# Attention pass: weighted sum split by head half, accumulator evacuation moved into the next pair, and engine orders and initial values adjusted to match

A Trainium2 kernel in raw Bass, reviewed for correctness before it was run.

## The reference

~~~python
import numpy as np
import jax
import jax.numpy as jnp
def _softmax(x, axis=-1):
    return jax.nn.softmax(x, axis=axis)
def _gelu(x):
    return jax.nn.gelu(x, approximate=True)
def _silu(x):
    return jax.nn.silu(x)
def _sigmoid(x):
    return jax.nn.sigmoid(x)
def _layernorm(x, axis=-1, eps=1e-05):
    m = jnp.mean(x, axis=axis, keepdims=True)
    v = jnp.var(x, axis=axis, keepdims=True)
    return (x - m) / jnp.sqrt(v + eps)
def _scatter_add(tgt, idx, src, axis=0):
    return tgt.at[idx].add(src)
def _segment_sum(src, seg, n):
    return jax.ops.segment_sum(src, seg, n)
kernel_name = 'mk_xattn_ffn_d1_seqx_r8_6ff82c'
def setup_inputs(seed: int=0):
    np.random.seed(seed)
    _w = jnp.asarray
    def _rec_inputs():
        import jax
        import jax.numpy as jnp
        _rk = jax.random.key(seed)
        x = -0.0002928 + 1 * jax.random.normal(jax.random.fold_in(_rk, 1), (16, 256, 128), jnp.float32)
        _lenS = 256 - jax.random.randint(jax.random.fold_in(_rk, 7), (16,), 0, max(1, 256 // 4) + 1, jnp.int32)
        _lenS2 = 1601 - jax.random.randint(jax.random.fold_in(_rk, 8), (16,), 0, max(1, 1601 // 4) + 1, jnp.int32)
        _ctx_1024P = jax.random.normal(jax.random.fold_in(_rk, 11), (16, 16, 128), jnp.float32)
        _ctx_1024c = jax.random.dirichlet(jax.random.fold_in(_rk, 511), 0.3 * jnp.ones((16,), jnp.float32), (16, 1601))
        _ctx_1024t = jnp.einsum('bsk,bkd->bsd', _ctx_1024c, _ctx_1024P)
        _ctx_1024t = _ctx_1024t * jax.lax.rsqrt(jnp.mean(jnp.square(_ctx_1024t)) + 1e-12) * 0.953939
        ctx_1024 = -1.39393e-06 + 0.999914 * (_ctx_1024t + 0.3 * jax.random.normal(jax.random.fold_in(_rk, 611), (16, 1601, 128), jnp.float32))
        return (x, ctx_1024)
    x, ctx_1024 = _rec_inputs()
    def _L0_xattn_setup():
        import jax, jax.numpy as jnp
        import numpy as np
        DIM = 128
        NUM_HEAD = 16
        DIM_HEAD = DIM // NUM_HEAD
        key = jax.random.key(seed)
        ks = jax.random.split(key, 11)
        B, S = (2, 256)
        s = 1.0 / np.sqrt(DIM)
        return {'query': jax.random.normal(ks[0], (B, S, DIM), jnp.float32), 'key': jax.random.normal(ks[1], (B, S, DIM), jnp.float32), 'value': jax.random.normal(ks[2], (B, S, DIM), jnp.float32), 'wq': jax.random.normal(ks[3], (DIM, DIM), jnp.float32) * s, 'bq': jax.random.normal(ks[4], (DIM,), jnp.float32) * s, 'wk': jax.random.normal(ks[5], (DIM, DIM), jnp.float32) * s, 'bk': jax.random.normal(ks[6], (DIM,), jnp.float32) * s, 'wv': jax.random.normal(ks[7], (DIM, DIM), jnp.float32) * s, 'bv': jax.random.normal(ks[8], (DIM,), jnp.float32) * s, 'wo': jax.random.normal(ks[9], (DIM, DIM), jnp.float32) * s, 'bo': jax.random.normal(ks[10], (DIM,), jnp.float32) * s}
    _L0_xattn_all = _L0_xattn_setup()
    _L0_xattn_in = {k: v for k, v in _L0_xattn_all.items() if k in ('wq', 'bq', 'wk', 'bk', 'wv', 'bv', 'wo', 'bo')}
    del _L0_xattn_all
    def _L0_ffn_setup():
        import jax, jax.numpy as jnp
        import numpy as np
        E = 32
        H = 128
        I = 64
        G = 8
        TKG = 4
        TOPK = 8
        NSH = 2
        SCALE = 2.5
        key = jax.random.key(seed)
        ks = jax.random.split(key, 10)
        s = 0.02
        return {'hidden_states': jax.random.normal(ks[0], (2, 128, H), jnp.float32), 'gate_w': jax.random.normal(ks[1], (E, H), jnp.float32) * s, 'gate_bias': jax.random.normal(ks[2], (E,), jnp.float32) * s, 'w_gate': jax.random.normal(ks[3], (E, I, H), jnp.float32) * s, 'w_up': jax.random.normal(ks[4], (E, I, H), jnp.float32) * s, 'w_down': jax.random.normal(ks[5], (E, H, I), jnp.float32) * s, 'sh_gate': jax.random.normal(ks[6], (I * NSH, H), jnp.float32) * s, 'sh_up': jax.random.normal(ks[7], (I * NSH, H), jnp.float32) * s, 'sh_down': jax.random.normal(ks[8], (H, I * NSH), jnp.float32) * s}
    _L0_ffn_all = _L0_ffn_setup()
    _L0_ffn_in = {k: v for k, v in _L0_ffn_all.items() if k in ('gate_w', 'gate_bias', 'w_gate', 'w_up', 'w_down', 'sh_gate', 'sh_up', 'sh_down')}
    del _L0_ffn_all
    return {'x': x, 'ctx_1024': ctx_1024, 'L0_xattn_wq': _L0_xattn_in['wq'], 'L0_xattn_bq': _L0_xattn_in['bq'], 'L0_xattn_wk': _L0_xattn_in['wk'], 'L0_xattn_bk': _L0_xattn_in['bk'], 'L0_xattn_wv': _L0_xattn_in['wv'], 'L0_xattn_bv': _L0_xattn_in['bv'], 'L0_xattn_wo': _L0_xattn_in['wo'], 'L0_xattn_bo': _L0_xattn_in['bo'], 'L0_ffn_gate_w': _L0_ffn_in['gate_w'], 'L0_ffn_gate_bias': _L0_ffn_in['gate_bias'], 'L0_ffn_w_gate': _L0_ffn_in['w_gate'], 'L0_ffn_w_up': _L0_ffn_in['w_up'], 'L0_ffn_w_down': _L0_ffn_in['w_down'], 'L0_ffn_sh_gate': _L0_ffn_in['sh_gate'], 'L0_ffn_sh_up': _L0_ffn_in['sh_up'], 'L0_ffn_sh_down': _L0_ffn_in['sh_down']}
def reference(x, ctx_1024, L0_xattn_wq, L0_xattn_bq, L0_xattn_wk, L0_xattn_bk, L0_xattn_wv, L0_xattn_bv, L0_xattn_wo, L0_xattn_bo, L0_ffn_gate_w, L0_ffn_gate_bias, L0_ffn_w_gate, L0_ffn_w_up, L0_ffn_w_down, L0_ffn_sh_gate, L0_ffn_sh_up, L0_ffn_sh_down):
    import jax
    import jax.numpy as jnp
    def _L0_xattn_ref(query, key, value, wq, bq, wk, bk, wv, bv, wo, bo):
        import jax, jax.numpy as jnp
        import numpy as np
        DIM = 128
        NUM_HEAD = 16
        DIM_HEAD = DIM // NUM_HEAD
        B, S, _ = query.shape
        def proj(x, w, b):
            y = x @ w.T + b
            return y.reshape(B, -1, NUM_HEAD, DIM_HEAD).transpose(0, 2, 1, 3)
        Q = proj(query, wq, bq).astype(jnp.float32)
        K = proj(key, wk, bk).astype(jnp.float32)
        V = proj(value, wv, bv).astype(jnp.float32)
        energy = jnp.einsum('bhqd,bhkd->bhqk', Q, K) / np.sqrt(DIM_HEAD).astype(np.float32)
        attn = jax.nn.softmax(energy, axis=-1)
        out = jnp.einsum('bhqk,bhkd->bhqd', attn, V)
        out = out.transpose(0, 2, 1, 3).reshape(B, S, DIM)
        return out @ wo.T + bo
    def _L0_ffn_ref(hidden_states, gate_w, gate_bias, w_gate, w_up, w_down, sh_gate, sh_up, sh_down):
        import jax, jax.numpy as jnp
        import numpy as np
        E = 32
        H = 128
        I = 64
        G = 8
        TKG = 4
        TOPK = 8
        NSH = 2
        SCALE = 2.5
        B, S, Hd = hidden_states.shape
        h = hidden_states.reshape(-1, Hd)
        logits = h.astype(jnp.float32) @ gate_w.T
        scores = jax.nn.sigmoid(logits)
        sc = scores + gate_bias
        grp = sc.reshape(-1, G, E // G)
        group_scores = jax.lax.top_k(grp, 2)[0].sum(-1)
        gidx = jax.lax.top_k(group_scores, TKG)[1]
        gmask = jnp.sum(jax.nn.one_hot(gidx, G, dtype=sc.dtype), axis=1)
        smask = jnp.repeat(gmask, E // G, axis=1)
        masked = jnp.where(smask > 0, sc, jnp.zeros_like(sc))
        tki = jax.lax.top_k(masked, TOPK)[1]
        tkw = jnp.take_along_axis(scores, tki, axis=1)
        tkw = tkw / (tkw.sum(-1, keepdims=True) + 1e-20)
        tkw = tkw * SCALE
        combine = (jax.nn.one_hot(tki, E, dtype=tkw.dtype) * tkw[..., None]).sum(1)
        g = jax.nn.silu(jnp.einsum('th,eih->tei', h, w_gate))
        u = jnp.einsum('th,eih->tei', h, w_up)
        routed = jnp.einsum('tei,ehi->th', g * u * combine[:, :, None], w_down)
        sg = jax.nn.silu(h @ sh_gate.T)
        shared = sg * (h @ sh_up.T) @ sh_down.T
        return (routed + shared).reshape(B, S, Hd)
    x = x + _L0_xattn_ref(_layernorm(x, axis=-1), ctx_1024, ctx_1024, L0_xattn_wq, L0_xattn_bq, L0_xattn_wk, L0_xattn_bk, L0_xattn_wv, L0_xattn_bv, L0_xattn_wo, L0_xattn_bo)
    x = x + _L0_ffn_ref(_layernorm(x, axis=-1), L0_ffn_gate_w, L0_ffn_gate_bias, L0_ffn_w_gate, L0_ffn_w_up, L0_ffn_w_down, L0_ffn_sh_gate, L0_ffn_sh_up, L0_ffn_sh_down)
    return x
_drawn_inputs = setup_inputs
def setup_inputs(seed=0):
    import zlib
    import numpy as np
    out = dict(_drawn_inputs(seed))
    spreads = {}
    factors = {'L0_xattn_bq': 3.131,
     'L0_xattn_bk': 8.0,
     'L0_ffn_gate_w': 8.0,
     'L0_ffn_gate_bias': 8.0,
     'L0_ffn_w_gate': 8.0,
     'L0_ffn_w_up': 8.0,
     'L0_ffn_w_down': 8.0,
     'L0_ffn_sh_gate': 8.0,
     'L0_ffn_sh_up': 8.0,
     'L0_ffn_sh_down': 8.0}
    for name, (base, spread) in spreads.items():
        noise = np.random.default_rng([zlib.crc32(name.encode()), seed]).standard_normal(out[name].shape)
        drawn = base * np.exp(spread * noise) if base else spread * noise
        out[name] = jnp.asarray(drawn.astype(out[name].dtype))
    for name, factor in factors.items():
        out[name] = (out[name] * factor).astype(out[name].dtype)
    return out
~~~

## The kernel before

This version passed the check below.

Parts that the change does not touch are left out, as marked.

~~~python
from contextlib import ExitStack
import numpy as np
import concourse.bass as bass
from concourse import mybir
F32 = mybir.dt.float32
BF16 = mybir.dt.bfloat16
ALU = mybir.AluOpType
ACT = mybir.ActivationFunctionType
AX = mybir.AxisListType
P = 128
B, SQ, D = 16, 256, 128
SK = 1601
NH, DH = 16, 8
QB = SQ // P
NC = (SK + P - 1) // P
LAST = SK - (NC - 1) * P
PAIRS = NH // 2
NPAIR = B * PAIRS
COPIES_K = (0, 0, 0, 1, 1, 2)
COPIES_Q = (0, 1, 2, 0, 1, 0)
NCOPY = len(COPIES_K)
ROWS = NCOPY * DH
VW = 32
NE, NI, TOPK, TOPG, NG = 32, 64, 8, 4, 8
EPJ = P // NI
UNITS = NE // EPJ
TB = 512
TT = TB // P
NBLK = B * SQ // TB
EPS = 1e-5
SCALE = 2.5
QSCALE = float(1.0 / np.sqrt(np.float32(DH)))
BANK = 512
REPLACED = -3.3e38
UNMATCHED = -3.0e38
SLOTS = 4
KEYS_OF = ((0, 401), (401, 400), (801, 400), (1201, 400))
QUARTERS = len(KEYS_OF)
ALL = UNITS + 1
PIECES = NPAIR // SLOTS - 1
PIECE = -(-3 * ALL * P // PIECES)
F32R = mybir.dt.float32r
class Steps:
# ... lines 44 to 50 left out
    def wait_apart(self, passed):
        self.wait()
        self.eng.sem_inc(passed, 1)
def project(nc, io, ke, qe, ve, kx, qx, qm):
    with ExitStack() as ctx:
        sb = lambda name, shape, dt=F32: ctx.enter_context(nc.sbuf_tensor(name, shape, dt))
        sem = lambda name: ctx.enter_context(nc.semaphore(name))
# ... lines 58 to 66 left out
        kp = sb("kp", [P, 2, 3, SK], BF16)
        qf, qr = sb("qf", [P, 2, SQ]), sb("qr", [P, 2, SQ])
        qp = sb("qp", [P, 2, 3, SQ], BF16)
        vs = sb("vs", [P, 2, PAIRS, NC, VW])
        st, mv = sb("st", [P, 2, QB, 6]), sb("mv", [P, 2, QB, 2])
        rs, rr = sb("rs", [P, 2, QB]), sb("rr", [P, 2, QB])
        xn, xt = sb("xn", [P, 2, QB, D]), sb("xt", [P, 2, SQ])
        ps = ctx.enter_context(nc.psum_tensor("ps1", [P, 8 * BANK], F32))
        k_ps = ps[:, 0:SK]
        v_ps = [ps[:, (4 + n) * BANK:(5 + n) * BANK].rearrange("p (c n) -> p c n", c=4) for n in range(2)]
        q_ps = ps[:, 6 * BANK:6 * BANK + SQ]
        t_ps = ps[:, 7 * BANK:7 * BANK + SQ]
        const_in, const_ready = sem("const_in"), sem("const_ready")
        ctx_in, x_in = two("ctx_in"), two("x_in")
        stored = two("stored")
# ... lines 82 to 90 left out
        GROUPS = [range(g, min(g + 4, NC)) for g in range(0, NC, 4)]
        NG4 = len(GROUPS)
        CONSTS = 16 * 7
        STORES = 16 * (2 * NCOPY + 1)
        @block.gpsimd
        def _(pool):
            for s in range(2):
                pool.sem_inc(stored[s], 16)
            for s in range(2):
                nc.gpsimd.memset(vs[:, s], 0.0).then_inc(const_ready, 1)
            nc.gpsimd.memset(eps[:], EPS).then_inc(const_ready, 1)
            pool.wait_ge(const_ready, 3)
            for s in range(2):
                for h in range(2):
                    nc.gpsimd.memset(vs[:, s, :, :, 9 * h + 8:9 * h + 9], 1.0).then_inc(const_ready, 1)
            with pool.Fori(0, B // 2) as i:
                for s in range(2):
                    n = 2 * i + s
                    pool.wait_ge(k_middle, n + 1)
                    nc.gpsimd.tensor_tensor(kp[:, s, 2], kr[:, s], kp[:, s, 1], ALU.subtract).then_inc(k_split, 1)
        @block.sync
        def _(sp):
# ... lines 113 to 126 left out
            def batch(i, s, last=False):
                b = 2 * i + s
                if not last:
                    sp.wait_ge(v_done, NG4 * b + 1)
                    load_ctx(b + 1, 1 - s)
                if not last and not (type(b) is int and b + 2 >= B):
                    sp.wait_ge(x_normed, b + 1)
                    load_x(b + 2, s)
# ... lines 135 to 151 left out
        def _(pe):
            pe.wait_ge(const_in, CONSTS)
            pe.sem_inc(v_done, 1)
            with pe.Fori(0, B // 2) as i:
                for s in range(2):
# ... lines 157 to 179 left out
        def _(act):
            act.wait_ge(const_in, CONSTS)
            act.wait_ge(const_ready, 7)
            act.sem_inc(q_whole, 1)
            nc.scalar.mul(bqk[:, 2:3], bqk[:, 0:1], QSCALE).then_inc(const_ready, 1)
            act.wait_ge(const_ready, 8)
            def deviation(n, s):
                act.wait_ge(var_ready, n + 1)
                nc.scalar.activation(rs[:, s], mv[:, s, :, 1], ACT.Sqrt, bias=eps[:]).then_inc(std_ready, 1)
            def batch(i, s, last=False):
# ... lines 190 to 193 left out
                act.wait_ge(x_turned, n + 1)
                nc.scalar.copy(xt[:, s], t_ps).then_inc(xt_ready, 1)
                act.wait_ge(k_rest, n + 2)
                nc.scalar.copy(kp[:, s, 1], kr[:, s]).then_inc(k_middle, 1)
                if not last:
                    deviation(n + 1, 1 - s)
                act.wait_ge(q_done, n + 1)
                nc.scalar.activation(qf[:, s], q_ps, ACT.Identity, bias=bqk[:, 2:3], scale=QSCALE).then_inc(q_whole, 1)
                act.wait_ge(q_whole, n + 2)
                nc.scalar.copy(qp[:, s, 0], qf[:, s]).then_inc(q_high, 1)
                act.wait_ge(q_rest, n + 1)
                nc.scalar.copy(qp[:, s, 1], qr[:, s]).then_inc(q_middle, 1)
            deviation(0, 0)
            with act.Fori(0, B // 2 - 1) as i:
# ... lines 208 to 212 left out
        def _(dve):
            dve.sem_inc(k_rest, 1)
            dve.sem_inc(v_ready, 2)
            PER = QB + 1
            step = Steps(dve, dve_step)
            def norm_a(n, s, uses):
                step.base, step.n = PER * n, 0
                dve.wait_ge(x_in[s], 16 * (uses + 1))
                for t in range(QB):
                    step.mark(nc.vector.bn_stats(st[:, s, t], xin[:, s, t]))
# ... lines 223 to 227 left out
                dve.wait_ge(std_ready, n + 1)
                step.mark(nc.vector.reciprocal(rr[:, s], rs[:, s]))
                step.wait()
                for t in range(QB):
                    last = nc.vector.tensor_scalar(xn[:, s, t], xin[:, s, t], mv[:, s, t, 0:1], rr[:, s, t:t + 1], ALU.subtract, ALU.mult)
                last.then_inc(x_normed, 1)
            def values(n, s, g):
                dve.wait_ge(v_done, NG4 * n + g + 2)
                chunks = GROUPS[g]
                w = P if g < NG4 - 1 else LAST
                for h in range(2):
                    out = vs[0:w, s, :, chunks[0]:chunks[-1] + 1, 9 * h:9 * h + DH].rearrange("p n c d -> p c n d")
                    src = v_ps[g % 2][0:w, 0:len(chunks)].rearrange("p c (n h d) -> p c n h d", h=2, d=DH)[:, :, :, h]
                    bias = bv[0:w].rearrange("p (n h d) -> p n h d", h=2, d=DH)[:, :, h].unsqueeze(1).broadcast_to([w, len(chunks), PAIRS, DH])
                    ins = nc.vector.tensor_tensor(out, src, bias, ALU.add)
                ins.then_inc(v_ready, 1)
            def batch(i, s, last=False):
                n = 2 * i + s
                dve.wait_ge(stored[s], STORES * i + 16)
                values(n, s, 0)
                values(n, s, 1)
                dve.wait_ge(k_high, n + 1)
                nc.vector.scalar_tensor_tensor(kr[:, s], k_ps, bqk[:, 1:2], kp[:, s, 0], ALU.add, ALU.subtract).then_inc(k_rest, 1)
                if not last:
                    norm_a(n + 1, 1 - s, i + s)
                values(n, s, 2)
                values(n, s, 3)
                dve.wait_ge(q_high, n + 1)
                nc.vector.tensor_tensor(qr[:, s], qf[:, s], qp[:, s, 0], ALU.subtract).then_inc(q_rest, 1)
                if not last:
                    norm_b(n + 1, 1 - s)
                dve.wait_ge(q_middle, n + 1)
                nc.vector.tensor_tensor(qp[:, s, 2], qr[:, s], qp[:, s, 1], ALU.subtract).then_inc(q_split, 1)
            norm_a(0, 0, 0)
            norm_b(0, 0)
            for s in range(SLOTS):
                nc.vector.memset(kx[s][:], 1.0)
                nc.vector.memset(qx[s][:], 0.0)
                nc.vector.memset(qm[s][:], 0.0)
            dve.wait_ge(const_in, CONSTS)
            dve.wait_ge(const_ready, 8)
            with dve.Fori(0, B // 2 - 1) as i:
                for s in range(2):
                    batch(i, s)
            for s in range(2):
                batch(B // 2 - 1, s, last=s == 1)
def attend(nc, io, ke, qe, ve, kx, qx, qm, att, wh, wl):
    with ExitStack() as ctx:
        sb = lambda name, shape, dt=F32: ctx.enter_context(nc.sbuf_tensor(name, shape, dt))
        sem = lambda name: ctx.enter_context(nc.semaphore(name))
        slots = lambda name: [sem(f"{name}{s}") for s in range(SLOTS)]
        ident = sb("ident2", [P, P])
        identb = sb("identb2", [P, P], BF16)
        pick = sb("pick", [P, 2 * (DH + 1)])
        vx = [sb(f"vx{s}", [P, NC * VW]) for s in range(SLOTS)]
        prob = [sb(f"prob{s}", [P, NC, 2 * SQ]) for s in range(2)]
        part_max = sb("part_max", [P, 2, 4, QUARTERS])
        neg, neg_rest = sb("neg", [P, 2, 4]), sb("neg_rest", [P, 2, 4])
        neg_parts = sb("neg_parts", [P, 2, 4, 3], BF16)
        neg_rows = [sb(f"neg_rows{s}", [3, 4 * P], BF16) for s in range(2)]
        ev = [sb(f"ev{s}", [P, 2 * SQ]) for s in range(2)]
        rsum = sb("rsum", [P, 2, 4])
        w_all = sb("w_all", [P, PIECES * PIECE])
        ps = ctx.enter_context(nc.psum_tensor("ps2", [P, 8 * BANK], F32))
        s_ps = [ps[:, n * BANK:(n + 1) * BANK] for n in range(3)]
        m_ps = [ps[:, n * BANK:(n + 1) * BANK] for n in range(3, 6)]
        o_ps = ps[:, 6 * BANK:7 * BANK]
        w_ps = ps[:, 7 * BANK:7 * BANK + 4 * (DH + 1)]
        t_ps = ps[:, 7 * BANK + 128:7 * BANK + 128 + 4 * P // 2].bitcast(BF16)[0:3]
        const_in, const_ready = sem("const_in2"), sem("const_ready2")
        w_in = sem("w_in")
        loaded, pair_done, neg_stored = slots("loaded"), slots("pair_done"), slots("neg_stored")
        max_scored, max_reduced = sem("max_scored"), sem("max_reduced")
        neg_ready, neg_split = sem("neg_ready"), sem("neg_split")
        neg_turned, neg_copied = sem("neg_turned"), sem("neg_copied")
        scored, exped = sem("scored"), sem("exped")
        evacuated, picked, normalised = sem("evacuated"), sem("picked"), sem("normalised")
        pool_step, dve_step, passed = sem("pool_step2"), sem("dve_step2"), sem("passed2")
        block = ctx.enter_context(nc.Block())
        MU = 4 * QUARTERS
        BODY = SLOTS * NC
        LOOPS = NPAIR // SLOTS - 1
        def of(i, t):
            return SLOTS * i + t, t % SLOTS, i + t // SLOTS
        def ring(x, body):
            return x % 3, x - 3 if x >= 3 else max(y for y in range(body) if y % 3 == x) - body
        @block.gpsimd
        def _(pool):
            nc.gpsimd.memset(ev[1][:], 1.0).then_inc(const_ready, 1)
            nc.gpsimd.memset(w_all[:, 3 * ALL * P:], 0.0).then_inc(const_ready, 1)
            pool.wait_ge(const_in, 32)
            nc.gpsimd.tensor_copy(identb[:], ident[:]).then_inc(const_ready, 1)
            def split(i, t, step):
                n, _, _ = of(i, t)
                a = t % 2
                pool.wait_ge(neg_ready, n + 1)
                pool.sem_inc(passed, 1)
                step.mark(nc.gpsimd.tensor_copy(neg_parts[:, a, :, 0], neg[:, a]))
                step.wait()
                step.mark(nc.gpsimd.tensor_tensor(neg_rest[:, a], neg[:, a], neg_parts[:, a, :, 0], ALU.subtract))
                step.wait_apart(passed)
                step.mark(nc.gpsimd.tensor_copy(neg_parts[:, a, :, 1], neg_rest[:, a]))
                step.wait()
                nc.gpsimd.tensor_tensor(neg_parts[:, a, :, 2], neg_rest[:, a], neg_parts[:, a, :, 1], ALU.subtract).then_inc(neg_split, 1)
            first = Steps(pool, pool_step)
            split(0, 0, first)
            split(0, 1, first)
            PER = 3 * SLOTS + 1
            pool.wait_ge(w_in, 16 * 6)
            pool.wait_ge(const_ready, 2)
            with pool.Fori(0, LOOPS) as i:
                step = Steps(pool, pool_step, 6 + PER * i)
                for t in range(SLOTS):
                    split(i, t + 2, step)
                    if t == 0:
                        at = bass.ds(i * PIECE, PIECE)
                        step.mark(nc.gpsimd.tensor_copy(wh[:, at], w_all[:, at]))
                    if t == 1:
                        step.wait()
                        nc.gpsimd.tensor_tensor(wl[:, at], w_all[:, at], wh[:, at].bitcast(F32), ALU.subtract)
            i = LOOPS
            step = Steps(pool, pool_step, 6 + PER * i)
            for t in range(SLOTS - 2):
                split(i, t + 2, step)
        @block.sync
        def _(sp):
            sp.dma_start(ident[:], io["ident"]).then_inc(const_in, 16)
            sp.dma_start(pick[:], io["pick"]).then_inc(const_in, 16)
            kep = ke.rearrange("b (n h r) c k -> (b n) h (r c) k", h=2, r=DH)
            qep = qe.rearrange("b (n h r) c q -> (b n) h (r c) q", h=2, r=DH)
            vep = ve.rearrange("b n p w -> (b n) p w")
            def load(i, t):
                n, s, uses = of(i, t)
                at = bass.ds(n, 1)
                sp.wait_ge(pair_done[s], uses + 1)
                for h in range(2):
                    rows, cols = slice(64 * h, 64 * h + ROWS), slice(SQ * h, SQ * h + SQ)
                    sp.dma_start(qm[s][rows, cols], qep[at, h].rearrange("a r q -> (a r) q")).then_inc(loaded[s], 16)
                    sp.dma_start(kx[s][rows, :], kep[at, h].rearrange("a r k -> (a r) k")).then_inc(loaded[s], 16)
                    sp.dma_start(qx[s][rows, cols], qep[at, h].rearrange("a r q -> (a r) q")).then_inc(loaded[s], 16)
                sp.dma_start(vx[s][:], vep[at].rearrange("a p w -> (a p) w")).then_inc(loaded[s], 16)
            def store_neg(i, t):
                n, s, uses = of(i, t)
                sp.wait_ge(neg_copied, n + 1)
                for h in range(2):
                    sp.dma_start(qx[s][64 * h + ROWS:64 * h + ROWS + 3, SQ * h:SQ * h + SQ],
                                 neg_rows[t % 2][:, SQ * h:SQ * h + SQ]).then_inc(neg_stored[s], 16)
            for t in range(3):
                load(0, t)
            for k, (name, shared) in enumerate((("w_gateT", "sh_gateT"), ("w_upT", "sh_upT"), ("w_downT", "sh_downT"))):
                sp.dma_start(w_all[:, k * ALL * P:(k * ALL + UNITS) * P], io[name]).then_inc(w_in, 16)
                sp.dma_start(w_all[:, (k * ALL + UNITS) * P:(k + 1) * ALL * P], io[shared]).then_inc(w_in, 16)
            store_neg(0, 0)
            with sp.Fori(0, LOOPS) as i:
                for t in range(SLOTS):
                    store_neg(i, t + 1)
                    load(i, t + 3)
            i = LOOPS
            store_neg(i, 1)
            load(i, 3)
            for t in range(1, SLOTS - 1):
                store_neg(i, t + 1)
        @block.tensor
        def _(pe):
            for s in range(SLOTS):
                pe.sem_inc(pair_done[s], 1)
            pe.wait_ge(const_in, 32)
            pe.wait_ge(const_ready, 3)
            def max_unit(i, t, u, prologue=False):
                n, s, uses = of(i, t)
                x = MU * (t if prologue else t - 2) + u
                bank, before = ring(x + (MU * (SLOTS - 2) if prologue else 0), MU * SLOTS)
                if u == 0:
                    pe.wait_ge(loaded[s], 16 * 7 * (uses + 1))
                if not prologue:
                    pe.wait_ge(max_reduced, 2 * MU + MU * SLOTS * i + before + 1)
                elif x >= 3:
                    pe.wait_ge(max_reduced, x - 2)
                a, w = KEYS_OF[u % QUARTERS]
                q = u // QUARTERS
                nc.tensor.matmul(m_ps[bank][:, 0:w], qm[s][:, q * P:(q + 1) * P], kx[s][:, a:a + w],
                                 start=True, stop=True).then_inc(max_scored, 1)
            def turn_neg(i, t):
                n, _, _ = of(i, t)
                pe.wait_ge(neg_split, n + 1)
                for u in range(4):
                    last = nc.tensor.transpose(t_ps[:, u * P:(u + 1) * P], neg_parts[:, t % 2, u], identb[:])
                last.then_inc(neg_turned, 1)
            def score(i, t, c):
                n, s, uses = of(i, t)
                bank, before = ring(NC * t + c, BODY)
                if c == 0:
                    pe.wait_ge(neg_stored[s], 16 * 2 * (uses + 1))
                pe.wait_ge(exped, BODY * i + before + 1 + 3)
                w = P if c < NC - 1 else LAST
                nc.tensor.matmul(s_ps[bank][0:w, :], kx[s][:, c * P:c * P + w], qx[s][:, :], start=True, stop=True).then_inc(scored, 1)
            def weigh(i, t, g):
                n, s, uses = of(i, t)
                if g == 0:
                    pe.wait_ge(evacuated, n + 1)
                for j in range(4):
                    c = min(4 * g + j, NC - 1)
                    if c < NC - 1 or j == 0:
                        pe.wait_ge(exped, BODY * i + NC * t + c + 1 + 3)
                    w, cols = (P, slice(0, 2 * SQ)) if c < NC - 1 else (LAST, slice(j * P, (j + 1) * P))
                    last = nc.tensor.matmul(o_ps[32 * j:32 * j + VW, cols], vx[s][0:w, c * VW:(c + 1) * VW], prob[t % 2][0:w, c, cols],
                                            start=g == 0, stop=c == NC - 1, skip_group_check=True)
                if g == 3:
                    last.then_inc(pair_done[s], 1)
            def pick_out(i, t):
                n, _, _ = of(i, t)
                pe.wait_ge(evacuated, n + 1)
                pe.wait_ge(normalised, n + 1)
                for u in range(4):
                    h = u // 2
                    last = nc.tensor.matmul(w_ps[:, u * (DH + 1):(u + 1) * (DH + 1)], ev[(t - 1) % 2][:, u * P:(u + 1) * P],
                                            pick[:, h * (DH + 1):(h + 1) * (DH + 1)], start=True, stop=True)
                last.then_inc(picked, 1)
            ORDER = "SMSMSMOSMSMSMTWSMSMSMSMWSMSMSMMMMWW"
            def pair(i, t, turn=True, ahead=True):
                n, _, _ = of(i, t)
                c = u = g = 0
                for what in ORDER:
                    if what == "S":
                        score(i, t, c)
                        c += 1
                    elif what == "M":
                        if ahead:
                            max_unit(i, t + 2, u)
                        u += 1
                    elif what == "W":
                        weigh(i, t, g)
                        g += 1
                    elif what == "O":
                        pe.wait_ge(neg_copied, n + 1)
                        pick_out(i, t)
                    elif turn:
                        pe.wait_ge(normalised, n + 2)
                        turn_neg(i, t + 1)
                assert (c, u, g) == (NC, MU, 4)
            for t in range(2):
                for u in range(MU):
                    max_unit(0, t, u, prologue=True)
            turn_neg(0, 0)
            with pe.Fori(0, LOOPS) as i:
                for t in range(SLOTS):
                    pair(i, t)
            i = LOOPS
            for t in range(SLOTS):
                pair(i, t, turn=t + 1 < SLOTS, ahead=t + 2 < SLOTS)
            pick_out(i, SLOTS)
        @block.scalar
        def _(act):
            act.wait_ge(const_ready, 3)
            act.sem_inc(exped, 3)
            act.sem_inc(evacuated, 1)
            def copy_neg(i, t):
                n, _, _ = of(i, t)
                act.wait_ge(neg_turned, n + 1)
                nc.scalar.copy(neg_rows[t % 2][:], t_ps).then_inc(neg_copied, 1)
            def pair(i, t, turn=True):
                n, s, uses = of(i, t)
                for c in range(NC):
                    act.wait_ge(scored, NC * n + c + 1)
                    w = P if c < NC - 1 else LAST
                    bank, _ = ring(NC * t + c, BODY)
                    nc.scalar.activation(prob[t % 2][0:w, c], s_ps[bank][0:w, :], ACT.Exp).then_inc(exped, 1)
                    if c == 6 and turn:
                        copy_neg(i, t + 1)
                act.wait_ge(pair_done[s], uses + 2)
                nc.scalar.copy(ev[t % 2][:], o_ps).then_inc(evacuated, 1)
            copy_neg(0, 0)
            with act.Fori(0, LOOPS) as i:
                for t in range(SLOTS):
                    pair(i, t)
            i = LOOPS
            for t in range(SLOTS):
                pair(i, t, turn=t + 1 < SLOTS)
        @block.vector
        def _(dve):
            dve.sem_inc(normalised, 1)
            def reduce_unit(i, t, u, prologue=False):
                n, _, _ = of(i, t)
                x = MU * (t + SLOTS - 2 if prologue else t - 2) + u
                bank, _ = ring(x, MU * SLOTS)
                q, k = u // QUARTERS, u % QUARTERS
                dve.wait_ge(max_scored, MU * n + u + 1)
                nc.vector.tensor_reduce(part_max[:, t % 2, q, k:k + 1], m_ps[bank][:, 0:KEYS_OF[k][1]],
                                        AX.X, ALU.max).then_inc(max_reduced, 1)
            def negate(i, t):
                n, _, _ = of(i, t)
                dve.wait_ge(max_reduced, MU * (n + 1))
                nc.vector.tensor_reduce(neg[:, t % 2], part_max[:, t % 2], AX.X, ALU.max, negate=True).then_inc(neg_ready, 1)
            def normalise(i, t, step):
                n, _, _ = of(i, t)
                dve.wait_ge(picked, n + 1)
                out = w_ps.rearrange("p (u r) -> p u r", u=4)
                step.mark(nc.vector.reciprocal(rsum[:, t % 2].unsqueeze(2), out[:, :, DH:DH + 1]))
                step.wait()
                to = att[:, bass.ds(n, 1)].rearrange("p a b (h d) -> p (a h) b d", h=2)
                nc.vector.tensor_tensor(to, out[:, :, 0:DH].rearrange("p (h b) d -> p h b d", h=2),
                                        rsum[:, t % 2].rearrange("p (h b) -> p h b", h=2).unsqueeze(3).broadcast_to([P, 2, QB, DH]),
                                        ALU.mult).then_inc(normalised, 1)
            def pair(i, t, step, ahead=True):
                for u in range(MU):
                    if ahead:
                        reduce_unit(i, t + 2, u)
                    if u == 4:
                        normalise(i, t, step)
                if ahead:
                    negate(i, t + 2)
            for t in range(2):
                for u in range(MU):
                    reduce_unit(0, t, u, prologue=True)
                negate(0, t)
            with dve.Fori(0, LOOPS) as i:
                step = Steps(dve, dve_step, SLOTS * i)
                for t in range(SLOTS):
                    pair(i, t, step)
            i = LOOPS
            step = Steps(dve, dve_step, SLOTS * i)
            for t in range(SLOTS):
                pair(i, t, step, ahead=t + 2 < SLOTS)
            normalise(i, SLOTS, step)
def mix(nc, io, att, out):
    with ExitStack() as ctx:
        sb = lambda name, shape, dt=F32: ctx.enter_context(nc.sbuf_tensor(name, shape, dt))
        sem = lambda name: ctx.enter_context(nc.semaphore(name))
        ident = sb("ident3", [P, P])
        identb = sb("identb3", [P, P], BF16)
        wo, gw = sb("wo", [P, D]), sb("gw", [P, NE])
        bo, gb = sb("bo", [P, D]), sb("gb", [P, NE])
        eps = sb("eps3", [P, 1])
        wg, wu = sb("wg", [P, UNITS + 1, P]), sb("wu", [P, UNITS + 1, P])
        wd = sb("wd", [P, UNITS + 1, D])
        spread_f = sb("spread_f", [3 * NE, UNITS, P])
        spread = sb("spread", [3 * NE, UNITS, P], BF16)
        x1 = [sb(f"x1{s}", [P, TT, D]) for s in range(2)]
        ht = [sb(f"ht{s}", [P, TB]) for s in range(2)]
        ct = [sb(f"ct{s}", [3 * NE, TB], BF16) for s in range(2)]
        xin = sb("xin3", [P, TT, D])
        ob, ot = sb("ob", [P, TT, D]), sb("ot", [P, TB])
        st, mv, rs = sb("st3", [P, TT, 6]), sb("mv3", [P, TT, 2]), sb("rs3", [P, TT])
        hn = sb("hn", [P, TT, D])
        score = sb("score", [P, TT, NE])
        biased, masked, left = sb("biased", [P, TT, NE]), sb("masked", [P, TT, NE]), sb("left", [P, TT, NE])
        hi, lo = sb("hi", [P, TT * NG, 2]), sb("lo", [P, TT * NG, 2])
        top, second = sb("top", [P, TT * NG]), sb("second", [P, TT * NG])
        gscore, gleft = sb("gscore", [P, TT, NG]), sb("gleft", [P, TT, NG])
        best = sb("best", [P, TT, 8])
        total = sb("total", [P, TT])
        cw, cr = sb("cw", [P, TT, NE]), sb("cr", [P, TT, NE])
        cp = sb("cp", [P, TT, 3, NE], BF16)
        sg = [sb(f"sg{n}", [P, TB]) for n in range(2)]
        gu = [sb(f"gu{n}", [P, TB]) for n in range(2)]
        hid = [sb(f"hid{n}", [P, TB]) for n in range(2)]
        y = sb("y", [P, TT, D])
        ps = ctx.enter_context(nc.psum_tensor("ps3", [P, 8 * BANK], F32))
        bank = lambda n: ps[:, n * BANK:(n + 1) * BANK]
        g_ps, u_ps, c_ps = [bank(0), bank(1)], [bank(2), bank(3)], [bank(4), bank(5)]
        y_ps = bank(6).rearrange("p (t d) -> p t d", t=TT)
        z_ps = bank(7)
        z_tiles = z_ps.rearrange("p (t d) -> p t d", t=TT)
        z_bf = z_ps.bitcast(BF16)[0:3 * NE, 0:TB]
        const_in, const_ready = sem("const_in3"), sem("const_ready3")
        x_in, ob_ready = sem("x_in3"), sem("ob_ready")
        pe_stage, act_stage, dve_stage = sem("pe_stage"), sem("act_stage"), sem("dve_stage")
# ... lines 595 to 599 left out
        ALL = UNITS + 1
        PE_ST, ACT_ST, DVE_ST = 5, 5, 4
        CONSTS = 12
        STEPS = 44
        def blocks(eng, prepare, expert_block):
# ... lines 605 to 610 left out
            expert_block(NBLK - 1, 1, lambda k: None)
        @block.gpsimd
        def _(pool):
            nc.gpsimd.memset(eps[:], EPS).then_inc(const_ready, 1)
            pool.wait_ge(const_in, 16 * CONSTS)
            nc.gpsimd.tensor_copy(identb[:], ident[:]).then_inc(const_ready, 1)
            nc.gpsimd.tensor_copy(spread[:], spread_f[:]).then_inc(const_ready, 1)
            def gather(n):
                for b2 in range(TT // QB):
                    src = att[:, bass.ds(1 + n * (PAIRS * TT // QB) + b2 * PAIRS, PAIRS)].rearrange("p a b c -> p b a c")
                    ins = nc.gpsimd.tensor_copy(ob[:, b2 * QB:(b2 + 1) * QB].rearrange("p b (a c) -> p b a c", a=PAIRS), src)
                ins.then_inc(ob_ready, 1)
            gather(0)
            with pool.Fori(1, NBLK) as n:
                pool.wait_ge(pe_stage, PE_ST * n - PE_ST + 1)
                pool.sem_inc(gathers, 1)
                gather(n)
        @block.sync
# ... lines 629 to 649 left out
        def _(pe):
            pe.wait_ge(const_in, 16 * CONSTS)
            pe.wait_ge(const_ready, 3)
            def prepare(n, s, k):
                if k == 0:
# ... lines 655 to 669 left out
                elif k == 14:
                    pe.wait_ge(dve_stage, DVE_ST * n + 4)
                    for t in range(TT):
                        last = nc.tensor.transpose(z_bf[:, t * P:(t + 1) * P], cp[:, t].rearrange("p c e -> p (c e)"), identb[:])
                else:
                    return
                last.then_inc(pe_stage, 1)
            def down(n, j):
                if j == 0:
                    pe.wait_ge(y_ready, n + 1)
                if j < UNITS:
                    pe.wait_ge(hidden, UNITS * n + j + 3)
                else:
                    pe.wait_ge(multiplied, ALL * n + j + 2)
                act_in = hid[j % 2] if j < UNITS else gu[j % 2]
                for t in range(TT):
                    last = nc.tensor.matmul(y_ps[:, t], act_in[:, t * P:(t + 1) * P], wd[:, j],
                                            start=j == 0 and t == 0, stop=j == ALL - 1, skip_group_check=True)
                if j == ALL - 1:
                    last.then_inc(y_done, 1)
# ... lines 690 to 708 left out
        def _(act):
            act.wait_ge(const_ready, 3)
            def prepare(n, s, k):
                if k == 1:
                    act.wait_ge(pe_stage, PE_ST * n + 1)
                    ins = nc.scalar.copy(ot[:], z_ps)
                elif k == 5:
                    act.wait_ge(dve_stage, DVE_ST * n + 2)
                    ins = nc.scalar.activation(rs[:], mv[:, :, 1], ACT.Sqrt, bias=eps[:])
                elif k == 8:
                    act.wait_ge(pe_stage, PE_ST * n + 3)
                    ins = nc.scalar.copy(ht[s][:], z_ps)
                elif k == 10:
                    act.wait_ge(pe_stage, PE_ST * n + 4)
                    ins = nc.scalar.activation(score[:].rearrange("p t e -> p (t e)"), z_ps[:, 0:TT * NE], ACT.Exp, scale=-1.0)
                elif k == 15:
                    act.wait_ge(pe_stage, PE_ST * n + 5)
                    ins = nc.scalar.copy(ct[s][:], z_bf)
                else:
                    return
                ins.then_inc(act_stage, 1)
            def expert_block(n, s, stage):
                for j in range(ALL):
# ... lines 732 to 735 left out
                    stage(j)
            act.sem_inc(silued, 1)
            blocks(act, prepare, expert_block)
        @block.vector
        def _(dve):
            dve.wait_ge(const_in, 16 * CONSTS)
            step = Steps(dve, dve_step)
            def prepare(n, s, k):
# ... lines 744 to 803 left out
                    elif k == 13:
# ... lines 805 to 826 left out
                        nc.vector.tensor_tensor(cp[:, :, 2], cr[:], cp[:, :, 1], ALU.subtract).then_inc(dve_stage, 1)
                        assert step.n == STEPS
            def expert_block(n, s, stage):
                for j in range(ALL):
# ... lines 831 to 841 left out
                nc.vector.tensor_tensor(y[:], y_ps, x1[s][:], ALU.add).then_inc(y_ready, 1)
            dve.sem_inc(multiplied, 1)
            dve.sem_inc(hidden, 2)
            dve.sem_inc(y_ready, 1)
            dve.sem_inc(y_stored, 16)
            blocks(dve, prepare, expert_block)
INPUTS = {
    "x": (B, SQ, D), "ctxT": (B, D, SK), "wqT": (D, D), "wkT": (D, D), "wvT": (D, D), "woT": (D, D),
    "bq": (D,), "bk": (D,), "bv": (D,), "bo": (D,), "gate_wT": (D, NE), "gate_bias": (NE,),
    "w_gateT": (D, NE * NI), "w_upT": (D, NE * NI), "w_downT": (P, UNITS * D),
# ... lines 852 to 854 left out
def build(nc, io, out):
    ke = nc.dram_tensor("k_parts", (B, P, NCOPY, SK), BF16).ap()
    qe = nc.dram_tensor("q_parts", (B, P, NCOPY, SQ), BF16).ap()
    ve = nc.dram_tensor("v_pairs", (B, PAIRS, P, NC * VW), F32).ap()
    with ExitStack() as ctx:
        sb = lambda name, shape, dt=F32: ctx.enter_context(nc.sbuf_tensor(name, shape, dt))
        att = sb("att", [P, NPAIR + 1, QB, 2 * DH])
        wh, wl = sb("wh", [P, PIECES * PIECE], F32R), sb("wl", [P, PIECES * PIECE], F32R)
        with ExitStack() as operands:
            slots = lambda name, width: [operands.enter_context(nc.sbuf_tensor(f"{name}{s}", [P, width], BF16)) for s in range(SLOTS)]
            kx, qx, qm = slots("kx", SK), slots("qx", 2 * SQ), slots("qm", 2 * SQ)
            project(nc, io, ke, qe, ve, kx, qx, qm)
            attend(nc, io, ke, qe, ve, kx, qx, qm, att, wh, wl)
# ... lines 868 to 879 left out
def kernel(x, ctx_1024, L0_xattn_wq, L0_xattn_bq, L0_xattn_wk, L0_xattn_bk, L0_xattn_wv, L0_xattn_bv,
# ... lines 881 to 897 left out
    for name, shape in INPUTS.items():
        a = np.ascontiguousarray(given[name])
        assert a.shape == shape, (name, a.shape)
        arrays[f"in_{name}"] = a
        io[name] = nc.dram_tensor(f"in_{name}", shape, mybir.dt.from_np(a.dtype), kind="ExternalInput").ap()
    out = nc.dram_tensor("out", (B, SQ, D), F32, kind="ExternalOutput").ap()
# ... lines 904 to 907 left out
~~~

## The change

The change smooths the tensor engine's schedule inside each pair of heads. The weighted sum over the keys is cut into seven smaller steps, two column halves for each of three chunk groups plus the remainder, and `ORDER` spreads them between the score and maximum matmuls. The scalar engine no longer stops at the end of a pair to evacuate `o_ps`; it evacuates the previous pair after the first exponential of the next. A memset of `o_ps` supplies the dummy first evacuation, and the sync engine issues the next load before it waits to store the negated maxima.

~~~diff
--- before.py
+++ after.py
@@ -306,15 +306,16 @@
         block = ctx.enter_context(nc.Block())
         MU = 4 * QUARTERS
         BODY = SLOTS * NC
         LOOPS = NPAIR // SLOTS - 1
+        EVAC = 1
+        WEIGHS = 2 * (NC // 4) + 1
         def of(i, t):
             return SLOTS * i + t, t % SLOTS, i + t // SLOTS
         def ring(x, body):
             return x % 3, x - 3 if x >= 3 else max(y for y in range(body) if y % 3 == x) - body
         @block.gpsimd
         def _(pool):
-            nc.gpsimd.memset(ev[1][:], 1.0).then_inc(const_ready, 1)
             nc.gpsimd.memset(w_all[:, 3 * ALL * P:], 0.0).then_inc(const_ready, 1)
             pool.wait_ge(const_in, 32)
             nc.gpsimd.tensor_copy(identb[:], ident[:]).then_inc(const_ready, 1)
             def split(i, t, step):
@@ -333,9 +334,9 @@
             split(0, 0, first)
             split(0, 1, first)
             PER = 3 * SLOTS + 1
             pool.wait_ge(w_in, 16 * 6)
-            pool.wait_ge(const_ready, 2)
+            pool.wait_ge(const_ready, 3)
             with pool.Fori(0, LOOPS) as i:
                 step = Steps(pool, pool_step, 6 + PER * i)
                 for t in range(SLOTS):
                     split(i, t + 2, step)
@@ -379,13 +380,13 @@
                 sp.dma_start(w_all[:, (k * ALL + UNITS) * P:(k + 1) * ALL * P], io[shared]).then_inc(w_in, 16)
             store_neg(0, 0)
             with sp.Fori(0, LOOPS) as i:
                 for t in range(SLOTS):
+                    load(i, t + 3)
                     store_neg(i, t + 1)
-                    load(i, t + 3)
             i = LOOPS
+            load(i, 3)
             store_neg(i, 1)
-            load(i, 3)
             for t in range(1, SLOTS - 1):
                 store_neg(i, t + 1)
         @block.tensor
         def _(pe):
@@ -420,20 +421,21 @@
                     pe.wait_ge(neg_stored[s], 16 * 2 * (uses + 1))
                 pe.wait_ge(exped, BODY * i + before + 1 + 3)
                 w = P if c < NC - 1 else LAST
                 nc.tensor.matmul(s_ps[bank][0:w, :], kx[s][:, c * P:c * P + w], qx[s][:, :], start=True, stop=True).then_inc(scored, 1)
-            def weigh(i, t, g):
+            def weigh(i, t, k):
                 n, s, uses = of(i, t)
-                if g == 0:
+                g, h = k // 2, k % 2
+                if k == 0:
                     pe.wait_ge(evacuated, n + 1)
                 for j in range(4):
                     c = min(4 * g + j, NC - 1)
-                    if c < NC - 1 or j == 0:
+                    if h == 0 and (c < NC - 1 or j == 0):
                         pe.wait_ge(exped, BODY * i + NC * t + c + 1 + 3)
-                    w, cols = (P, slice(0, 2 * SQ)) if c < NC - 1 else (LAST, slice(j * P, (j + 1) * P))
+                    w, cols = (P, slice(SQ * h, SQ * h + SQ)) if c < NC - 1 else (LAST, slice(j * P, (j + 1) * P))
                     last = nc.tensor.matmul(o_ps[32 * j:32 * j + VW, cols], vx[s][0:w, c * VW:(c + 1) * VW], prob[t % 2][0:w, c, cols],
                                             start=g == 0, stop=c == NC - 1, skip_group_check=True)
-                if g == 3:
+                if k == WEIGHS - 1:
                     last.then_inc(pair_done[s], 1)
             def pick_out(i, t):
                 n, _, _ = of(i, t)
                 pe.wait_ge(evacuated, n + 1)
@@ -442,9 +444,9 @@
                     h = u // 2
                     last = nc.tensor.matmul(w_ps[:, u * (DH + 1):(u + 1) * (DH + 1)], ev[(t - 1) % 2][:, u * P:(u + 1) * P],
                                             pick[:, h * (DH + 1):(h + 1) * (DH + 1)], start=True, stop=True)
                 last.then_inc(picked, 1)
-            ORDER = "SMSMSMOSMSMSMTWSMSMSMSMWSMSMSMMMMWW"
+            ORDER = "SMSMSMMSMOSMSWMSMTMSWMSMSWMSMMSWMSMWWW"
             def pair(i, t, turn=True, ahead=True):
                 n, _, _ = of(i, t)
                 c = u = g = 0
                 for what in ORDER:
@@ -463,9 +465,9 @@
                         pick_out(i, t)
                     elif turn:
                         pe.wait_ge(normalised, n + 2)
                         turn_neg(i, t + 1)
-                assert (c, u, g) == (NC, MU, 4)
+                assert (c, u, g) == (NC, MU, WEIGHS)
             for t in range(2):
                 for u in range(MU):
                     max_unit(0, t, u, prologue=True)
             turn_neg(0, 0)
@@ -479,34 +481,39 @@
         @block.scalar
         def _(act):
             act.wait_ge(const_ready, 3)
             act.sem_inc(exped, 3)
-            act.sem_inc(evacuated, 1)
             def copy_neg(i, t):
                 n, _, _ = of(i, t)
                 act.wait_ge(neg_turned, n + 1)
                 nc.scalar.copy(neg_rows[t % 2][:], t_ps).then_inc(neg_copied, 1)
+            def evacuate(i, t):
+                _, s, uses = of(i, t - 1)
+                act.wait_ge(pair_done[s], uses + 2)
+                nc.scalar.copy(ev[(t - 1) % 2][:], o_ps).then_inc(evacuated, 1)
             def pair(i, t, turn=True):
                 n, s, uses = of(i, t)
                 for c in range(NC):
+                    if c == EVAC:
+                        evacuate(i, t)
                     act.wait_ge(scored, NC * n + c + 1)
                     w = P if c < NC - 1 else LAST
                     bank, _ = ring(NC * t + c, BODY)
                     nc.scalar.activation(prob[t % 2][0:w, c], s_ps[bank][0:w, :], ACT.Exp).then_inc(exped, 1)
                     if c == 6 and turn:
                         copy_neg(i, t + 1)
-                act.wait_ge(pair_done[s], uses + 2)
-                nc.scalar.copy(ev[t % 2][:], o_ps).then_inc(evacuated, 1)
             copy_neg(0, 0)
             with act.Fori(0, LOOPS) as i:
                 for t in range(SLOTS):
                     pair(i, t)
             i = LOOPS
             for t in range(SLOTS):
                 pair(i, t, turn=t + 1 < SLOTS)
+            evacuate(i, SLOTS)
         @block.vector
         def _(dve):
             dve.sem_inc(normalised, 1)
+            nc.vector.memset(o_ps, 1.0).then_inc(const_ready, 1)
             def reduce_unit(i, t, u, prologue=False):
                 n, _, _ = of(i, t)
                 x = MU * (t + SLOTS - 2 if prologue else t - 2) + u
                 bank, _ = ring(x, MU * SLOTS)
~~~

## The check

The check is the build for the chip, then a run in the instruction-level simulator with its race detector on. The run must end, and the outputs must be finite and agree with the reference within bounds. The ways it can end:

A. it passes
B. a data race: two accesses to the same memory (SBUF, PSUM or DRAM) that nothing orders, a PSUM bank conflict among them
C. a semaphore race: a wait that different increments can meet, or an increment or clear that is not ordered with a wait and can change what the wait sees
D. deadlock or hang: instructions wait on each other for ever, whether the build finds the cycle, the simulator stops, or the run times out
E. NaN or inf turns up in an output or on the way
F. wrong values: finite, but they differ from the reference by more than the check allows
G. a read of memory that was never written or still holds another tile's data, or an access out of bounds
H. the build refuses the kernel: no space, an operand or instruction that the hardware rules do not allow, or a check of the builder such as low-precision accumulation
I. the chip stops the program with an error

## The review, before the run

Numbers: `NC` = 13, `LAST` = 65, `MU` = 16, `LOOPS` = 31, `WEIGHS` = 2*3+1 = 7. The new `ORDER` holds 13 S, 16 M, 7 W, one O and one T, so the assert holds.

**Evacuation counts.** `evacuate(i, t)` runs once per pair, 128 times, plus `evacuate(i, SLOTS)`, giving 129. Pair n's `weigh` and `pick_out` wait for `evacuated` n+1, and the final `pick_out` (n = 128) waits for 129. `evacuate(0, 0)` waits `pair_done[3]` >= 1, met by the `pe.sem_inc`. Later calls wait uses+2, which is the initial 1 plus uses+1 completions. Safe.

**Buffers.** `prob[t % 2]` is rewritten in pair n+2. By then the scalar engine has waited in pair n+1 for `pair_done` of pair n, so its readers are finished. `ev` is rewritten only after a `pair_done` that follows the older `pick_out` in the tensor engine's order. `o_ps` is overwritten only after `pe.wait_ge(evacuated, n + 1)`. Safe.

**Initial values.** The DVE memset covers all 128 partitions and 512 columns of `o_ps`. `const_ready` now totals two from gpsimd and one from DVE, and every waiter asks for 3, so no partial count is ambiguous. `ev[1]` is fully written by the first evacuation before `pick_out` reads it.

**Deadlock.**
- Five Ms precede O. The vector engine therefore has units 0 to 4 available before `normalise`, which waits for `picked`.
- T follows u = 7, whose bank needs only the reduction of u = 4, and that comes before `normalise`.
- The scalar engine's `copy_neg` after c = 6 needs T at position 18. The first W that waits for a later exponential (c = 7) is at position 26.
- Six scores precede the first W, and all thirteen precede the last three.

No cycle.

**Sync order.** `load(i, t + 3)` needs pair n-1 done. `store_neg(i, t + 1)` needs a copy made during pair n. The loads still number 3+124+1 = 128 and the stores 1+124+3 = 128. A load and a store touch disjoint rows of `qx`. Safe.

**PSUM bank 7.** O waits `neg_copied` before writing `w_ps`, and T waits `normalised` n+2 before writing `t_ps`. This is unchanged and safe.

**Accumulation in `o_ps`: the place that deserves the least trust.** The bank is exactly 512 fp32 columns. Each quadrant j used to receive one opening matmul over all 512 columns. Now k = 0 writes columns 0:256 and k = 1 writes columns 256:512, and both carry `start=g == 0`, which is true.

The Trainium skill's PSUM page says that a starting matmul clears the written-bits of the whole 2 KiB bank on the quadrants it writes, not only of its own columns. The kernel already relies on this in `mix`: `start=j == 0 and t == 0` lets t = 1..3 open on cleared bits, block after block. The version before passed with that line.

For each quadrant the sequence is:
1. k = 0 writes columns 0:256 with the sums of chunk j (chunks 0 to 3 over the four quadrants) and sets their bits.
2. k = 1 starts again in the same bank and quadrant. It clears the bits of 0:256, leaves the data, and sets bits on 256:512.
3. k = 2 (g = 1, h = 0, `start` false) finds 0:256 clear and overwrites. Chunks 0 to 3 of the first head are lost.
4. k = 3 accumulates correctly on 256:512. Everything after that accumulates normally.

`skip_group_check=True` silences the check on overlapping groups. The race detector has nothing to report because all the writers are in the tensor engine's order.

The first head of every pair therefore attends to keys 512 to 1600 only. The ones column loses the same chunks, so the result is a properly normalised softmax over 1089 of 1601 keys: finite and plausible. Half the heads are wrong in every batch. The error passes through `wo` and the layernorm into top-k routing, where small shifts change experts.

The repair is a start only on k = 0, `start=k == 0`. Then k = 1 finds its columns' bits clear and overwrites them.

**Numerics otherwise.** The exponentials and the split maxima are unchanged, and the denominators stay positive.

Chances: A 3%, B 2%, C 1%, D 2%, E 1%, F 89%, G 1%, H 1%, I 0%.

Forecast: F

## The result

The version gave wrong values.

~~~text
output 0 (16, 256, 128): relative error 7.512e-02 (under 2e-2 is asked for); farthest at (4, 120, 15): -5.031822681427002 for 2.334920644760132
~~~

## The repair

A later version passed the same check. Against the failing version:

~~~diff
--- before.py
+++ after.py
@@ -427,19 +427,19 @@
                 g, h = k // 2, k % 2
                 if k == 0:
                     pe.wait_ge(evacuated, n + 1)
                 for j in range(4):
                     c = min(4 * g + j, NC - 1)
                     if h == 0 and (c < NC - 1 or j == 0):
                         pe.wait_ge(exped, BODY * i + NC * t + c + 1 + 3)
                     w, cols = (P, slice(SQ * h, SQ * h + SQ)) if c < NC - 1 else (LAST, slice(j * P, (j + 1) * P))
                     last = nc.tensor.matmul(o_ps[32 * j:32 * j + VW, cols], vx[s][0:w, c * VW:(c + 1) * VW], prob[t % 2][0:w, c, cols],
-                                            start=g == 0, stop=c == NC - 1, skip_group_check=True)
+                                            start=k == 0, stop=c == NC - 1, skip_group_check=True)
                 if k == WEIGHS - 1:
                     last.then_inc(pair_done[s], 1)
             def pick_out(i, t):
                 n, _, _ = of(i, t)
                 pe.wait_ge(evacuated, n + 1)
                 pe.wait_ge(normalised, n + 1)
                 for u in range(4):
                     h = u // 2
                     last = nc.tensor.matmul(w_ps[:, u * (DH + 1):(u + 1) * (DH + 1)], ev[(t - 1) % 2][:, u * P:(u + 1) * P],
~~~

## Why

**The fault.** In `weigh`, each of the three full chunk groups is now cut into two column halves. `g, h = k // 2, k % 2` gives k = 0 and k = 1 the same g = 0, and the columns are `slice(SQ * h, SQ * h + SQ)`. The flag stayed `start=g == 0`, so both halves of the first group start an accumulation. `o_ps` is `ps[:, 6 * BANK:7 * BANK]`, exactly one bank of 512 fp32 columns, so both halves lie in that bank. For a given j both also write the same 32 partitions, `o_ps[32 * j:32 * j + VW, cols]`.

The Trainium skill's PSUM page says that a starting matmul clears the written-bits of the whole 2 KiB bank on the quadrants it writes. It leaves the data. A later matmul without start adds where a bit is set and overwrites where it is clear.

**Order of events, for quadrant j in one pair:**
1. k = 0 starts, writes chunk j into columns 0:256 and sets their bits.
2. k = 1 starts again. It clears the bits of 0:256, writes chunk j into 256:512 and sets those bits.
3. k = 2 (g = 1, h = 0, no start) finds 0:256 clear. It overwrites chunk j with chunk 4 + j and sets the bits.
4. k = 3 adds chunk 4 + j to 256:512. Step k = 4 adds to 0:256, k = 5 adds to 256:512, and k = 6 adds the last chunk to columns `j * P` to `(j + 1) * P`.

Over the four quadrants, columns 0:256 lose chunks 0 to 3, which are keys 0 to 511. Those columns belong to the first head of the pair. The column of ones in `vx` is lost for the same chunks, so numerator and denominator stay consistent. The result is a softmax over 1089 of 1601 keys, finite and wrong.

This happens in all 128 pairs, to one head of each. That fits a whole-output relative error of 7.512e-02 against a limit of 2e-2.

Nothing else objects. All these matmuls run in the tensor engine's own order, so there is no race between them. `skip_group_check=True` asks for the group check to be skipped.

The version before was right because its g = 0 matmul covered all 512 columns: one start per quadrant and pair.

**The repair.** Only one line differs: `start=k == 0`.
- k = 0 clears the bits of the whole bank in each quadrant, which also removes the bits left by the previous pair. It opens columns 0:256.
- k = 1 has no start. It finds 256:512 clear, overwrites there and sets the bits.
- k = 2 finds the bits of 0:256 still set and adds.

This is a cure. The lost partial sums are kept, and no check is loosened: `skip_group_check=True` stands in both versions. `down` in `mix` uses the same idiom with `start=j == 0 and t == 0`.

**What has nothing to do with it.** The repaired version keeps the new `ORDER`, the moved `evacuate`, the DVE memset of `o_ps`, the `const_ready` counts and the swapped `load` and `store_neg`, and it passes. None of them caused the failure.

**Not settled.** The farthest element, -5.03 for 2.33, would fit a token whose top-k experts changed after the attention error. No intermediate values are shown, so that path is not established. The size 7.512e-02 was not derived from the 512 lost keys either.

## On a chip

Yes, it would do harm on a chip. The Trainium skill's PSUM page reports, measured on trn2, that a second start in the same bank and quadrant clears the first group's bits, so that the first group's next matmul overwrites its partial sum, with no error raised. The kernel itself was not run on a chip in anything shown.

## The review in hindsight

The review was right in both letter and cause. The deciding step was to list the `weigh` matmuls of one quadrant in order and apply the clearing rule to the whole bank instead of to the columns written: "k = 1 starts again in the same bank and quadrant. It clears the bits of 0:256, leaves the data". It then followed the bits one step further, to k = 2, where the loss takes place.

It also compared the line with `start=j == 0 and t == 0` in `mix`, a correct use of the same rule in a version that had passed. Its proposed `start=k == 0` is the line of the repair. The places it closed as safe (evacuation counts, sync order, initial values, deadlock) all remain in the version that passed.

One sentence went further than the code shows: that the error passes "into top-k routing, where small shifts change experts". That is plausible given the size of the farthest error, but no run isolates it.

## What to carry to other kernels

When a matmul into one PSUM bank is split by columns, recheck its start flag: a start clears the written-bits of the whole bank on the quadrants it writes, not only of its own columns. Where several column ranges accumulate at the same time, give each round of accumulation one start per bank and quadrant, on the first matmul issued there, and let the other, disjoint column ranges open on the cleared bits. Write out the bits after each matmul, at least through the first one in each column range that should accumulate after the last start, because here the loss took place at such a matmul and gave finite, plausible numbers. Where `skip_group_check=True` is set, do that trace by hand, since neither the build nor the race detector stopped this version.
